# A change to a kernel

A Trainium2 kernel in raw Bass. Each change is traced through the code before it is run; then its result is given, and at the end why.

## The kernel

This version passes the check below. Parts that the changes do not touch are left out, as marked.

~~~python
from contextlib import ExitStack, contextmanager
import numpy as np
import concourse.bass as bass
# ... lines 4 to 9 stand in the diff
AX = mybir.AxisListType.X
P = 128
B, S, D = 16, 64, 128
NTOK = B * S
NT = NTOK // P
HALF = NTOK // 2
TH = NT // 2
H, HD = 16, 8
FF = 512
NC = FF // P
NP1, N1 = 8, 64
NE, HID = 8, 384
HC = HID // P
NPAR = 14 + 2 * NC
ROUND = 1.5 * 2.0**23
# ... lines 25 to 28 left out
        self.current, self.past, self.stage = [], [], 0
    def sb(self, name, shape, dt=F32):
        self.buf[name] = self.stack.enter_context(self.nc.sbuf_tensor(name, [P, *shape], dt))
        return self.buf[name]
    def __getitem__(self, name):
        return self.buf[name]
def stage_semaphores(nc, ch, *names):
    sems = [nc.alloc_semaphore(f"{n}_{ch.stage}") for n in names]
    ch.current += sems
    return sems
@contextmanager
def stage_block(nc, ch):
    if ch.past:
        nc.clear_and_free_semaphores(ch.past)
    with nc.Block() as block:
        yield block
    ch.past, ch.current = ch.current, []
    ch.stage += 1
def tile_cols(t, n=P):
    return bass.ds(t * n, n)
def load_inputs(nc, ch, ins, cst):
    def line(v):
        return v.rearrange("(a n) -> a n", a=1)
# ... lines 52 to 178 stand in the diff
    with ExitStack() as st:
        stats_done, agg_done, var_done, root_done, normed, turned, stored = stage_semaphores(
            nc, ch, "stats_done", "agg_done", "var_done", "root_done", "normed", "turned", "stored")
        block = st.enter_context(stage_block(nc, ch))
        @block.vector
        def _(dve):
            for t in range(NT):
                dve.bn_stats(ch["stats"][:, t, :], src[:, t, :]).then_inc(stats_done, 1)
# ... lines 187 to 190 left out
            if rms:
                dve.tensor_tensor(var[:, :], mv[:, :, 0], mv[:, :, 0], ALU.mult).then_inc(var_done, 1)
                dve.wait_ge(var_done, 1)
                dve.scalar_tensor_tensor(out=var[:, :], in0=var[:, :], scalar=eps, in1=mv[:, :, 1], op0=ALU.add,
                                         op1=ALU.add).then_inc(var_done, 1)
# ... lines 196 to 206 left out
        def _(pool):
            pool.wait_ge(var_done, 2)
            pool.tensor_tensor(rstd[:, :], var[:, :], ch["minus_half"][:, :], ALU.pow).then_inc(root_done, 1)
        if featT is not None:
            @block.tensor
            def _(pe):
                for half in range(2):
                    for i in range(TH):
                        t = half * TH + i
                        pe.wait_ge(normed, t + 1)
                        mm = pe.transpose(psum[:, half, i * P:(i + 1) * P], dst[:, t, :], ch["identf"][:, :])
                    mm.then_inc(turned, 1)
            @block.scalar
            def _(act):
                for half in range(2):
                    act.wait_ge(turned, half + 1)
                    cols = featT[:, half * HALF:(half + 1) * HALF]
                    scale = par[:, gain:gain + 1] if gain is not None else 1.0
                    bias = par[:, shift:shift + 1] if shift is not None else 0.0
                    act.activation(cols, psum[:, half, :], ACT.Identity, scale=scale, bias=bias).then_inc(stored, 1)
                act.wait_ge(stored, 2)
        if out is not None:
            @block.sync
            def _(sp):
                rows = out.rearrange("(t b) s d -> (b s) t d", b=2)
                for half in range(2):
                    sp.wait_ge(normed, TH * (half + 1))
                    sp.dma_start(rows[:, half * TH:(half + 1) * TH, :], dst[:, half * TH:(half + 1) * TH, :])\
                        .then_inc(stored, 16)
                sp.wait_ge(stored, 32)
def small_qkv(nc, ch, wq, wk, wv, srcq, srckv, bias=False, rotated=None):
    psum, par = ch["psum"], ch["params"]
# ... lines 239 to 241 left out
    with ExitStack() as st:
        qk_done, qk_kept, v_done, v_kept, rot_done, rot_kept, mixed, mixed_k = stage_semaphores(
            nc, ch, "qk_done", "qk_kept", "v_done", "v_kept", "rot_done", "rot_kept", "mixed", "mixed_k")
        block = st.enter_context(stage_block(nc, ch))
# ... lines 246 to 256 left out
        def _(pe):
            four(pe, (wq, wk), qk_done)
            for half in range(2):
                for i in range(TH):
                    mm = pe.matmul(psum[:, 4 + half, i * P:(i + 1) * P], srckv[:, tile_cols(half * TH + i)], wv,
                                   start=True, stop=True)
                mm.then_inc(v_done, 1)
            if rotated is not None:
                four(pe, rotated, rot_done, qk_kept)
        @block.scalar
        def _(act):
            for n in range(4):
                act.wait_ge(qk_done, n + 1)
                act.activation(QK[n // 2][:, n % 2, :], psum[:, n, :], ACT.Identity,
                               bias=par[:, 10 + n:11 + n] if bias else 0.0).then_inc(qk_kept, 1)
# ... lines 272 to 278 left out
        def _(dve):
# ... lines 280 to 284 left out
                    dve.tensor_tensor(v, p, ch["rows"][:, 0, :].unsqueeze(1).to_broadcast([P, TH, D]), ALU.add)\
# ... lines 286 to 288 left out
            if rotated is not None:
                for n in range(4):
# ... lines 291 to 293 left out
                    dve.tensor_tensor(x, x, ch["cos"][:, :].unsqueeze(1).to_broadcast([P, NT, S]), ALU.mult)\
# ... lines 295 to 297 left out
                    dve.tensor_tensor(x, x, r, ALU.add).then_inc(mixed, 1)
                dve.wait_ge(mixed, 8)
            dve.wait_ge(v_kept, 2)
        if rotated is not None:
            @block.gpsimd
            def _(pool):
                for n in range(4):
                    r = ch["rot"][:, n, :].rearrange("p (t s) -> p t s", s=S)
# ... lines 306 to 312 stand in the diff
    pad, AT = ch["pad"], ch["AT"]
    with ExitStack() as st:
        (keys_spread, query_placed, scores_done, max_done, pad_max, centred, exp_done, pad_done, sum_done, sum_pad,
         inverse_done, probs_done, turned, turned_kept, values_placed, pv_done, out_kept) = stage_semaphores(
# ... lines 317 to 319 left out
        block = st.enter_context(stage_block(nc, ch))
        def rounds(eng, before, step):
            before()
            step(0, 0)
            with eng.Fori(0, NT // 2 - 2) as i:
                step(2 * i + 1, 1)
                step(2 * i + 2, 0)
            for t in range(NT - 3, NT):
# ... lines 328 to 333 stand in the diff
                pool.wait_ge(scores_done, t + 1)
                k = ch["KP"][:, :, tile_cols(t, S)]
                pool.tensor_tensor(Kx[:, s, :, :, :], k.unsqueeze(2).to_broadcast([P, 2, 8, S]),
                                   ch["head_of"][:, :].unsqueeze(1).unsqueeze(3).to_broadcast([P, 2, 8, S]),
                                   ALU.mult).then_inc(keys_spread, 1)
            def normalise(t, s):
                pool.wait_ge(inverse_done, t + 1)
                pool.wait_ge(turned, t + 1)
# ... lines 342 to 344 left out
            def before():
                pool.sem_inc(probs_done, 2)
# ... lines 347 to 355 left out
        def _(act):
            def place_query(t, s):
                act.wait_ge(scores_done, t + 1)
                for b in range(2):
                    rows = slice(64 * b, 64 * b + 64)
                    act.activation(Qd[rows, s, :, 64 * b:64 * b + 64], ch["QP"][rows, :, tile_cols(t, S)], ACT.Copy)\
                        .then_inc(query_placed, 1)
            def place_values(t, s):
                act.wait_ge(pv_done, t + 1)
                for b in range(2):
                    for odd in range(2):
                        src = ch["V"][64 * b:64 * b + 64, bass.ds(t, 1), :].rearrange(
                            "p a (g m o d) -> p (a g) m o d", g=4, m=2, o=2)[:, :, :, odd, :]
                        dst = Vd[64 * odd:64 * odd + 64, s, b, :, :].rearrange("p g (a d) -> p g a d", d=HD)
# ... lines 370 to 486 left out
def project_add(nc, ch, wo, dst, adds, featT=None, feat_bias=None):
    psum, AT = ch["psum"], ch["AT"]
# ... lines 489 to 491 left out
        block = st.enter_context(stage_block(nc, ch))
# ... lines 493 to 520 left out
            def _(act):
                for half in range(2):
                    act.wait_ge(feat_done, half + 1)
                    act.activation(featT[:, half * HALF:(half + 1) * HALF], psum[:, 2 + half, :], ACT.Identity,
                                   bias=ch["params"][:, feat_bias:feat_bias + 1]).then_inc(feat_kept, 1)
                act.wait_ge(feat_kept, 2)
def inner_steps(nc, ch, steps=8, dt=0.1):
    psum, xs, ctx = ch["psum"], ch["XT"], ch["LT"]
# ... lines 529 to 535 left out
        block = st.enter_context(stage_block(nc, ch))
# ... lines 537 to 539 left out
        def _(pe):
            with pe.Fori(0, steps) as i:
                for h in range(2):
                    pe.wait_ge(tanh_done[h], i + 1)
                    pe.matmul(psum[:, h, :], ch["wctx"][:, :], half_of(ctx, h), start=True, stop=False)
                    pe.wait_ge(state_done[h], i + 1)
                    pe.matmul(psum[:, h, :], ch["wx"][:, :], half_of(xs, h), start=False, stop=True)\
                        .then_inc(pre_done[h], 1)
        @block.scalar
        def _(act):
            def parts(h, i):
                act.wait_ge(state_done[h], i + 1)
                act.wait_ge(drift_done[h], i + 1)
                act.activation(slowed[:, h, :], w[:, h, :], ACT.Copy, scale=1.0 - dt).then_inc(parts_done[h], 1)
                act.activation(pulled[:, h, :], half_of(xs, h), ACT.Copy, scale=dt * dt).then_inc(parts_done[h], 1)
# ... lines 555 to 596 left out
def turn_add(nc, ch, featT, dst, add):
    psum = ch["psum"]
    with ExitStack() as st:
        turned, added = stage_semaphores(nc, ch, "turned", "added")
        block = st.enter_context(stage_block(nc, ch))
        @block.tensor
        def _(pe):
            for half in range(2):
                for i in range(TH):
                    mm = pe.transpose(psum[:, half, i * P:(i + 1) * P], featT[:, tile_cols(half * TH + i)],
                                      ch["identf"][:, :])
                mm.then_inc(turned, 1)
        @block.vector
        def _(dve):
            for half in range(2):
                dve.wait_ge(turned, half + 1)
                cols = slice(half * TH, (half + 1) * TH)
                dve.tensor_tensor(dst[:, cols, :], psum[:, half, :].rearrange("p (t d) -> p t d", d=D),
                                  add[:, cols, :], ALU.add).then_inc(added, 1)
            dve.wait_ge(added, 2)
def gelu_mlp(nc, ch, x0, x2, dst):
    psum, XT = ch["psum"], ch["XT"]
    with ExitStack() as st:
# ... lines 620 to 654 stand in the diff
                cols = slice(half * TH, (half + 1) * TH)
# ... lines 656 to 661 stand in the diff
    dve.tensor_scalar(tmp, tmp, ROUND + 127.0, ROUND - 128.0, ALU.min, ALU.max).then_inc(chain, 1)
    dve.wait_ge(chain, at + 2)
    return dve.tensor_scalar(dst, tmp, -ROUND, None, ALU.add)
def quantized_ffn(nc, ch, x, dst):
    psum, identf, identb = ch["psum"], ch["identf"], ch["identb"]
    wT = ch["wternT"]
    w1T, w2T = wT[:, 0, :], wT[:, 1, :].rearrange("p (c d) -> p c d", d=D)
    with ExitStack() as st:
        def sb(n, shape, dt=F32):
            return st.enter_context(nc.sbuf_tensor(n, [P, *shape], dt))
# ... lines 672 to 677 left out
        (chain, x_quantized, x_turned, x_kept, rows_done, rows_kept, hid_done, grid_done, centre_done, conv_done,
         silu_done, h_turned, h_quantized, hq_turned, hq_kept, down_done, added) = stage_semaphores(
# ... lines 680 to 682 left out
        block = st.enter_context(stage_block(nc, ch))
# ... lines 684 to 691 left out
        def _(dve):
            n = 0
            def own(ins):
                nonlocal n
                ins.then_inc(chain, 1)
                n += 1
                dve.wait_ge(chain, n)
# ... lines 699 to 702 left out
            own(dve.tensor_scalar(back[:, 0, :], amax[:, 0, :], ch["wmean"][:, 0:1], 1.0 / 127.0, ALU.mult, ALU.mult))
# ... lines 704 to 733 left out
                own(dve.tensor_scalar(back[:, 1, t:t + 1], amax[:, 1, t:t + 1], ch["wmean"][:, 1:2], 1.0 / 127.0,
                                      ALU.mult, ALU.mult))
# ... lines 736 to 814 left out
def wide_attention(nc, ch, w_qkv, w_o, dst):
    psum, XT = ch["psum"], ch["XT"]
    Pr, PT, mx, den, rden = (ch[n] for n in ("Pr", "PT", "mx", "den", "rden"))
    with ExitStack() as st:
        def sb(n, shape):
            return st.enter_context(nc.sbuf_tensor(n, [P, *shape], F32))
        W, Wo = sb("W", [2, 3, 2, N1]), sb("Wo", [2, D])
        QK, Vp, ctx = sb("QK", [2, 2, NTOK]), sb("Vp", [2, 2, NT, N1]), sb("ctx", [2, NTOK])
        loaded = stage_semaphores(nc, ch, "loaded0", "loaded1")
# ... lines 824 to 830 left out
        block = st.enter_context(stage_block(nc, ch))
# ... lines 832 to 839 left out
        def _(sp):
            def load(j, s):
                sp.wait_ge(v_done, 2 * j + 2)
                for par in range(2):
                    h = 2 * j + par
                    sp.dma_start(W[:, s, :, par, :], w_qkv[bass.ds(h, 1)].rearrange("h a v n -> v (h a) n"))\
                        .then_inc(loaded[s], 16)
                sp.wait_ge(out_done, j + 1)
                sp.dma_start(Wo[:, s, :], w_o[bass.ds(j * P, P), :]).then_inc(loaded_out[s], 16)
            load(0, 0)
            load(1, 1)
            with sp.Fori(1, NP1 // 2) as i:
                load(2 * i, 0)
                load(2 * i + 1, 1)
# ... lines 854 to 969 left out
        def _(pool):
            def step(j, i, s, one, two):
                pool.wait_ge(inverse_done, j + 1)
                pool.tensor_tensor(Pr[:, s, :, :], Pr[:, s, :, :], rden[:, s, :].unsqueeze(2).to_broadcast([P, 16, S]),
                                   ALU.mult).then_inc(probs_done, 1)
            pairs(pool, lambda: None, step)
        @block.vector
        def _(dve):
# ... lines 978 to 987 left out
            def before():
                dve.sem_inc(centred, 1)
                dve.sem_inc(ctx_kept, 4)
                dve.sem_inc(added, 2)
                centre(0, 0)
            def step(j, i, s, one, two):
                dve.wait_ge(exp_done, j + 1)
                dve.tensor_reduce(den[:, s, :], Pr[:, s, :, :], AX, ALU.add).then_inc(sum_done, 1)
                dve.wait_ge(sum_done, j + 1)
                dve.reciprocal(rden[:, s, :], den[:, s, :]).then_inc(inverse_done, 1)
                dve.wait_ge(pv_done, j + 3)
                dve.wait_ge(out_done, j + 1)
                for half in range(2):
                    dve.tensor_copy(ctx[:, s, half * HALF:(half + 1) * HALF], psum[:, half, :])\
                        .then_inc(ctx_kept, 1)
                if one:
                    centre(j + 1, 1 - s)
                dve.wait_ge(out_done, j + 3)
                for half in range(2):
                    rows = dst[:, half * TH:(half + 1) * TH, :]
                    dve.wait_ge(added, 2 * j + half + 1)
# ... lines 1009 to 1071 stand in the diff
        def units(eng, step):
            with eng.Fori(0, NE // 2 - 1) as i:
                for k in range(4):
# ... lines 1075 to 1106 stand in the diff
                pe.wait_ge(added, 4 * u + 4)
                for i4 in range(TH):
                    for c in range(HC):
                        mm = pe.matmul(psum[:, 6 + k % 2, i4 * P:(i4 + 1) * P], prod[:, k % 2, c, tile_cols(i4)],
                                       Wd[:, s, c, :], start=(c == 0), stop=(c == HC - 1))
                mm.then_inc(down_done, 1)
            def step(u, i, k, ahead):
# ... lines 1114 to 1119 stand in the diff
        @block.scalar
        def _(act):
            def gate(u, k):
                for c in range(HC):
# ... lines 1124 to 1129 stand in the diff
        @block.vector
        def _(dve):
            def multiply(u, k):
                dve.wait_ge(down_done, u + 1)
                for c in range(HC):
                    dve.wait_ge(silu_done, 3 * u + c + 4)
                    dve.wait_ge(up_done, 3 * u + c + 1)
                    dve.tensor_tensor(prod[:, k % 2, c, :], psum[:, HC + c, :], sg[:, c, :], ALU.mult)\
                        .then_inc(prod_done, 1)
            def add(u, i, k):
# ... lines 1140 to 1142 left out
                for i4 in range(TH):
                    t = half * TH + i4
                    dve.scalar_tensor_tensor(out=dst[:, t, :], in0=psum[:, 6 + half, i4 * P:(i4 + 1) * P],
                                             scalar=comb[:, t, bass.ds(2 * i + k // 2, 1)], in1=dst[:, t, :],
                                             op0=ALU.mult, op1=ALU.add).then_inc(added, 1)
            def step(u, i, k, ahead):
                if ahead:
# ... lines 1150 to 1155 stand in the diff
def decoder(nc, ins, cst, out):
    with ExitStack() as stack:
        ch = Chip(nc, stack)
        ch.buf["psum"] = stack.enter_context(nc.psum_tensor("psum", [P, 8, 512], F32))
# ... lines 1160 to 1179 left out
        ch.sb("identf", [P])
        ch.sb("identb", [P], BF16)
        ch.sb("ones", [P])
        ch.sb("causal", [S], BF16)
        ch.sb("causalf", [S])
        ch.sb("head_of", [8])
        ch.sb("iota8", [NE])
        ch.sb("cos", [S])
        ch.sb("sin", [S])
        ch.sb("wqkv0", [3 * D])
# ... lines 1190 to 1195 stand in the diff
        ch.sb("bw1", [NC, D])
        ch.sb("bw2", [FF])
        ch.sb("wtern", [2, FF], BF16)
        ch.sb("wternT", [2, FF], BF16)
        ch.sb("convw", [NC, 3])
        ch.sb("absum", [2])
        ch.sb("wmean", [2])
        ch.sb("winv", [2])
        ch.sb("ywo", [4, D])
        ch.sb("yw", [4 * D])
        ch.sb("mrot", [2, D])
        ch.sb("wrout", [NE])
        ch.sb("comb", [NT, NE])
        ch.sb("rows", [3, D])
        ch.sb("prow", [P])
        ch.sb("params", [NPAR])
        X, R, A, XT, CT, LT = (ch[n] for n in ("X", "R", "A", "XT", "CT", "LT"))
        load_inputs(nc, ch, ins, cst)
# ... lines 1214 to 1220 stand in the diff
        turn_add(nc, ch, XT, A, A)
        norm(nc, ch, A, R, XT, gain=4, shift=5)
        gelu_mlp(nc, ch, X, A, R)
        norm(nc, ch, R, X, XT)
        small_qkv(nc, ch, ch["xwq"][:, :], ch["xwkr"][:, 0, :], ch["xwkr"][:, 1, :], XT, CT)
        small_attention(nc, ch, zero_keys=2 * S)
# ... lines 1227 to 1232 left out
        yw = ch["yw"]
# ... lines 1234 to 1236 left out
        norm(nc, ch, R, X)
        norm(nc, ch, X, R, XT, gain=8, eps=1e-6, rms=True)
        small_qkv(nc, ch, ch["mwq"][:, :], ch["mwk"][:, :], ch["mwv"][:, :], XT, XT,
                  rotated=(ch["mrot"][:, 0, :], ch["mrot"][:, 1, :]))
# ... lines 1241 to 1251 stand in the diff
        block = st.enter_context(stage_block(nc, ch))
        @block.vector
        def _(dve):
            dve.tensor_tensor(dst[:, :, :], dst[:, :, :], add[:, :, :], ALU.add).then_inc(added, 1)
            dve.wait_ge(added, 1)
def constants():
# ... lines 1258 to 1261 left out
    return {
# ... lines 1263 to 1265 left out
        "iota8": np.tile(np.arange(NE, dtype=np.float32), (P, 1)),
# ... lines 1267 to 1269 left out
def kernel(**inputs):
# ... lines 1271 to 1275 left out
    arrays, ins, cst = {}, {}, {}
# ... lines 1277 to 1286 left out
~~~

## The check

Each version is built for the chip and then run in the instruction-level simulator with its race detector on. The run must end, and the outputs must be finite and agree with the reference within bounds. A version can fail by a data race, a semaphore race, a deadlock, NaN or inf, wrong values, a read of memory that it has not written, or a refusal by the build. The simulator fills memory that was never written with NaN and refuses most reads of bytes that still belong to an earlier tile.

## Change 1, to the kernel above

~~~diff
--- before.py
+++ after.py
@@ -4,6 +4,7 @@
 from concourse import mybir
 F32 = mybir.dt.float32
 BF16 = mybir.dt.bfloat16
+F32R = mybir.dt.float32r
 U32 = mybir.dt.uint32
 ALU = mybir.AluOpType
 ACT = mybir.ActivationFunctionType
@@ -52,127 +53,83 @@
     def row(v):
         return v.rearrange("(a n) -> a n", a=1).to_broadcast([P, v.shape[0]])
     prow = ch["prow"]
-    plain = [
+    first = [
         (ch["X"][:, :, :], ins["x"].rearrange("(t b) s d -> (b s) t d", b=2)),
         (ch["identf"][:, :], cst["identf"]),
-        (ch["A"][:, :, :], ins["ctx_1024"].rearrange("(t b) s d -> (b s) t d", b=2)),
+        (ch["wqkv0"][:, :], ins["L0_attn_qkv_w"]),
         (ch["causalf"][:, :], cst["causal"]), (ch["head_of"][:, :], cst["head_of"]),
-        (ch["cos"][:, :], cst["cos"]), (ch["sin"][:, :], cst["sin"]),
-        (ch["wqkv0"][:, :], ins["L0_attn_qkv_w"]), (ch["wo0"][:, :], ins["L0_attn_out_w"]),
+        (ch["rows"][:, 0, :], row(ins["L0_attn_qkv_b"][2 * D:3 * D])),
+    ]
+    for n, name in enumerate(["L0_attn_g_attn", "L0_attn_b_attn", "L0_attn_g1", "L0_attn_b1", "L0_attn_g2",
+                              "L0_attn_b2", "L0_attn_b_inl", "L0_attn_out_b", "L1_ffn_g1", "L1_ffn_g2"]):
+        first.append((prow[n:n + 1, :], line(ins[name])))
+    for n in range(4):
+        for b in range(2):
+            first.append((prow[10 + n:11 + n, 64 * b:64 * b + 64], line(ins["L0_attn_qkv_b"][64 * n:64 * n + 64])))
+    first.append((prow[14:14 + NC, :], ins["L0_attn_ff_b1"].rearrange("(c p) -> c p", p=P)))
+    first.append((prow[14 + NC:NPAR, :], ins["L0_ffn_conv_b"].rearrange("(c p) -> c p", p=P)))
+    later = [
+        (ch["wo0"][:, :], ins["L0_attn_out_w"]),
+        (ch["rows"][:, 1, :], row(ins["L0_attn_out_b"])),
         (ch["wctx"][:, :], ins["L0_attn_w_ctx"]), (ch["wx"][:, :], ins["L0_attn_w_x"]),
         (ch["ffw1"][:, :], ins["L0_attn_ff_w1"]),
         (ch["ffw2"][:, :, :], ins["L0_attn_ff_w2"].rearrange("(c p) d -> p c d", p=P)),
+        (ch["rows"][:, 2, :], row(ins["L0_attn_ff_b2"])),
+        (ch["C"][:, :, :], ins["ctx_1024"].rearrange("(t b) s d -> (b s) t d", b=2)),
         (ch["xwq"][:, :], ins["L0_xattn_Wq"]), (ch["xwkv"][:, :], ins["L0_xattn_Wkv"]),
         (ch["xwo"][:, :], ins["L0_xattn_Wo"]),
         (ch["bw1"][:, :, :], ins["L0_ffn_w1"].rearrange("(c p) d -> p c d", p=P)),
         (ch["bw2"][:, :], ins["L0_ffn_w2"]),
         (ch["convw"][:, :, :], ins["L0_ffn_conv_w"].rearrange("(c p) a k -> p c (a k)", p=P)),
+        (ch["cos"][:, :], cst["cos"]), (ch["sin"][:, :], cst["sin"]),
+        (ch["iota8"][:, :], cst["iota8"]),
         (ch["ywo"][:, 0, :], ins["L1_xattn_w_q"]), (ch["ywo"][:, 1, :], ins["L1_xattn_w_k"]),
         (ch["ywo"][:, 2, :], ins["L1_xattn_w_v"]), (ch["ywo"][:, 3, :], ins["L1_xattn_w_o"]),
         (ch["mwq"][:, :], ins["L1_ffn_wq"]), (ch["mwk"][:, :], ins["L1_ffn_wk"]),
         (ch["mwv"][:, :], ins["L1_ffn_wv"]), (ch["mwo"][:, :], ins["L1_ffn_wo"]),
         (ch["wrout"][:, :], ins["L1_ffn_w_router"]),
-        (ch["iota8"][:, :], cst["iota8"]),
-        (ch["rows"][:, 0, :], row(ins["L0_attn_qkv_b"][2 * D:3 * D])),
-        (ch["rows"][:, 1, :], row(ins["L0_attn_out_b"])),
-        (ch["rows"][:, 2, :], row(ins["L0_attn_ff_b2"])),
     ]
-    for n, name in enumerate(["L0_attn_g_attn", "L0_attn_b_attn", "L0_attn_g1", "L0_attn_b1", "L0_attn_g2",
-                              "L0_attn_b2", "L0_attn_b_inl", "L0_attn_out_b", "L1_ffn_g1", "L1_ffn_g2"]):
-        plain.append((prow[n:n + 1, :], line(ins[name])))
-    for n in range(4):
-        for b in range(2):
-            plain.append((prow[10 + n:11 + n, 64 * b:64 * b + 64], line(ins["L0_attn_qkv_b"][64 * n:64 * n + 64])))
-    plain.append((prow[14:14 + NC, :], ins["L0_attn_ff_b1"].rearrange("(c p) -> c p", p=P)))
-    plain.append((prow[14 + NC:NPAR, :], ins["L0_ffn_conv_b"].rearrange("(c p) -> c p", p=P)))
+    for e in range(2):
+        for n, name in enumerate(("L1_ffn_wg", "L1_ffn_wu")):
+            later.append((ch["We"][:, e, n * HID:(n + 1) * HID], ins[name][e]))
+        later.append((ch["Wd"][:, e, :, :], ins["L1_ffn_wd"][e].rearrange("(c p) d -> p c d", p=P)))
+    ch.arriving, ch.all_arrived = nc.alloc_semaphore("arriving"), 16 * len(later)
     with ExitStack() as st:
-        loaded, small_done, absum_done, total_done, scaled, ternary, turned, kept, ctx_turned, ones_set = stage_semaphores(
-            nc, ch, "loaded", "small_done", "absum_done", "total_done", "scaled", "ternary", "turned", "kept",
-            "ctx_turned", "ones_set")
+        loaded, small_done, ones_set, turned, kept = stage_semaphores(
+            nc, ch, "loaded", "small_done", "ones_set", "turned", "kept")
         psum = ch["psum"]
         block = st.enter_context(stage_block(nc, ch))
-        all_loaded = 16 * len(plain)
+        all_loaded = 16 * len(first)
         @block.sync
         def _(sp):
-            for dst, src in plain[0::2]:
+            for dst, src in first[0::2]:
                 sp.dma_start(dst, src).then_inc(loaded, 16)
+            for dst, src in later:
+                sp.dma_start(dst, src).then_inc(ch.arriving, 16)
         @block.gpsimd
         def _(pool):
             pool.memset(ch["minus_half"][:, :], -0.5).then_inc(small_done, 1)
             pool.memset(ch["Qd"][:, :, :, :], 0.0).then_inc(small_done, 1)
             pool.memset(ch["Vd"][:, :, :, :, :], 0.0).then_inc(small_done, 1)
-            pool.wait_ge(small_done, 3)
             pool.wait_ge(loaded, all_loaded)
-            for m in range(2):
-                pool.tensor_copy(ch["xwkr"][:, m, :].rearrange("p (h d) -> p h d", d=HD),
-                                 ch["xwkv"][:, m * HD:(m + 1) * HD].unsqueeze(1).to_broadcast([P, H, HD]))\
-                    .then_inc(small_done, 1)
-            for m, w in enumerate(("mwq", "mwk")):
-                src = ch[w][:, :].rearrange("p (h r d) -> p h r d", r=2, d=HD // 2)
-                dst = ch["mrot"][:, m, :].rearrange("p (h r d) -> p h r d", r=2, d=HD // 2)
-                pool.tensor_scalar(dst[:, :, 0, :], src[:, :, 1, :], -1.0, None, ALU.mult).then_inc(small_done, 1)
-                pool.tensor_copy(dst[:, :, 1, :], src[:, :, 0, :]).then_inc(small_done, 1)
-            pool.wait_ge(small_done, 9)
             pool.tensor_copy(ch["identb"][:, :], ch["identf"][:, :]).then_inc(small_done, 1)
             pool.tensor_copy(ch["causal"][:, :], ch["causalf"][:, :]).then_inc(small_done, 1)
-            pool.wait_ge(small_done, 11)
+            pool.wait_ge(small_done, 5)
         @block.scalar
         def _(act):
-            for dst, src in plain[1::2]:
+            for dst, src in first[1::2]:
                 act.dma_start(dst, src).then_inc(loaded, 16)
-            for half in range(2):
-                act.wait_ge(ctx_turned, half + 1)
-                act.activation(ch["CT"][:, half * HALF:(half + 1) * HALF], psum[:, half, :], ACT.Copy).then_inc(kept, 1)
-            act.wait_ge(ctx_turned, 3)
-            act.activation(ch["yw"][:, :], psum[:, 2, :], ACT.Copy).then_inc(kept, 1)
-            act.wait_ge(ctx_turned, 4)
+            act.wait_ge(turned, 1)
             act.activation(ch["params"][:, :], psum[:, 6, 0:NPAR], ACT.Copy).then_inc(kept, 1)
-            act.wait_ge(kept, 4)
+            act.wait_ge(kept, 1)
         @block.vector
         def _(dve):
             dve.memset(ch["ones"][:, :], 1.0).then_inc(ones_set, 1)
-            dve.wait_ge(loaded, all_loaded)
-            dve.tensor_reduce(ch["absum"][:, 0:1], ch["bw1"][:, :, :].rearrange("p c d -> p (c d)"), AX, ALU.add,
-                              apply_absolute_value=True).then_inc(absum_done, 1)
-            dve.tensor_reduce(ch["absum"][:, 1:2], ch["bw2"][:, :], AX, ALU.add,
-                              apply_absolute_value=True).then_inc(absum_done, 1)
-            dve.wait_ge(total_done, 1)
-            dve.tensor_scalar(ch["wmean"][:, :], psum[:, 3, 0:2], 1.0 / (FF * D), 1e-5, ALU.mult, ALU.max)\
-                .then_inc(scaled, 1)
-            dve.wait_ge(scaled, 1)
-            dve.reciprocal(ch["winv"][:, :], ch["wmean"][:, :]).then_inc(scaled, 1)
-            dve.wait_ge(scaled, 2)
-            for m, w in enumerate((ch["bw1"][:, :, :].rearrange("p c d -> p (c d)"), ch["bw2"][:, :])):
-                dve.tensor_scalar(w, w, ch["winv"][:, m:m + 1], ROUND, ALU.mult, ALU.add).then_inc(scaled, 1)
-                dve.wait_ge(scaled, 3 + 2 * m)
-                dve.tensor_scalar(w, w, -ROUND, 1.0, ALU.add, ALU.min).then_inc(scaled, 1)
-                dve.wait_ge(scaled, 4 + 2 * m)
-                dve.tensor_scalar(ch["wtern"][:, m, :], w, -1.0, None, ALU.max).then_inc(ternary, 1)
-            dve.wait_ge(turned, 1)
-            for m in range(2):
-                dve.tensor_copy(ch["wternT"][:, m, :], psum[:, 4 + m, 0:FF // 2].bitcast(BF16)).then_inc(ternary, 1)
-            dve.wait_ge(ternary, 4)
+            dve.wait_ge(ones_set, 1)
         @block.tensor
         def _(pe):
             pe.wait_ge(loaded, all_loaded)
-            for half in range(2):
-                for i in range(TH):
-                    mm = pe.transpose(psum[:, half, i * P:(i + 1) * P], ch["A"][:, half * TH + i, :], ch["identf"][:, :])
-                mm.then_inc(ctx_turned, 1)
-            for i in range(4):
-                mm = pe.transpose(psum[:, 2, i * P:(i + 1) * P], ch["ywo"][:, i, :], ch["identf"][:, :])
-            mm.then_inc(ctx_turned, 1)
-            pe.transpose(psum[:, 6, 0:NPAR], prow[0:NPAR, :], ch["identf"][0:NPAR, 0:NPAR]).then_inc(ctx_turned, 1)
-            pe.wait_ge(absum_done, 2)
-            pe.wait_ge(ones_set, 1)
-            pe.matmul(psum[:, 3, 0:2], ch["ones"][:, :], ch["absum"][:, :], start=True, stop=True).then_inc(total_done, 1)
-            pe.wait_ge(ternary, 2)
-            pe.wait_ge(small_done, 10)
-            for m in range(2):
-                for c in range(NC):
-                    mm = pe.transpose(psum[:, 4 + m, c * 64:(c + 1) * 64].bitcast(BF16),
-                                      ch["wtern"][:, m, c * P:(c + 1) * P], ch["identb"][:, :])
-            mm.then_inc(turned, 1)
+            pe.transpose(psum[:, 6, 0:NPAR], prow[0:NPAR, :], ch["identf"][0:NPAR, 0:NPAR]).then_inc(turned, 1)
 def norm(nc, ch, src, dst, featT=None, gain=None, shift=None, eps=1e-5, rms=False, out=None):
     psum, par = ch["psum"], ch["params"]
     mv, rstd, var = ch["mv"], ch["rstd"], ch["var"]
@@ -306,7 +263,7 @@
                     pool.wait_ge(rot_kept, n + 1)
                     pool.tensor_tensor(r, r, ch["sin"][:, :].unsqueeze(1).to_broadcast([P, NT, S]), ALU.mult)\
                         .then_inc(mixed_k, 1)
-def small_attention(nc, ch, causal=False, zero_keys=0):
+def small_attention(nc, ch, causal=False, zero_keys=0, arrivals=False):
     psum = ch["psum"]
     scale = float(HD) ** -0.5
     Qd, Kx, Vd, Pr, Pn, PT, mx, den, rden = (ch[n] for n in ("Qd", "Kx", "Vd", "Pr", "Pn", "PT", "mx", "den", "rden"))
@@ -328,6 +285,10 @@
                 step(t, t % 2)
         def has(t, ahead):
             return not isinstance(t, int) or 0 <= t + ahead < NT
+        if arrivals:
+            @block.sync
+            def _(sp):
+                sp.wait_ge(ch.arriving, ch.all_arrived)
         @block.gpsimd
         def _(pool):
             def spread_keys(t, s):
@@ -620,35 +581,90 @@
         hidden = st.enter_context(nc.sbuf_tensor("hidden", [P, NC, NTOK], F32))
         up_done, gelu_done, down_done, rest_done, added = stage_semaphores(
             nc, ch, "up_done", "gelu_done", "down_done", "rest_done", "added")
+        absum_done, total_done, scaled, ternary, ctx_turned, ctx_kept, yw_turned, ternary_turned, ready, prepared, w_high = \
+            stage_semaphores(nc, ch, "absum_done", "total_done", "scaled", "ternary", "ctx_turned", "ctx_kept",
+                             "yw_turned", "ternary_turned", "ready", "prepared", "w_high")
         block = st.enter_context(stage_block(nc, ch))
         @block.tensor
         def _(pe):
-            for half in range(2):
+            def up(half):
                 for c in range(NC):
                     if half:
                         pe.wait_ge(gelu_done, c + 1)
                     pe.matmul(psum[:, c, :], ch["ffw1"][:, c * P:(c + 1) * P], XT[:, half * HALF:(half + 1) * HALF],
                               start=True, stop=True).then_inc(up_done, 1)
-            for half in range(2):
+            def down(half):
                 pe.wait_ge(gelu_done, NC * (half + 1))
                 for i in range(TH):
                     for c in range(NC):
                         mm = pe.matmul(psum[:, 4 + half, i * P:(i + 1) * P], hidden[:, c, tile_cols(half * TH + i)],
                                        ch["ffw2"][:, c, :], start=(c == 0), stop=(c == NC - 1))
                 mm.then_inc(down_done, 1)
+            up(0)
+            for half in range(2):
+                for i in range(TH):
+                    mm = pe.transpose(psum[:, 6 + half, i * P:(i + 1) * P], ch["C"][:, half * TH + i, :],
+                                      ch["identf"][:, :])
+                mm.then_inc(ctx_turned, 1)
+            pe.wait_ge(absum_done, 2)
+            pe.matmul(psum[:, 5, 0:2], ch["ones"][:, :], ch["absum"][:, :], start=True, stop=True).then_inc(total_done, 1)
+            up(1)
+            pe.wait_ge(ctx_kept, 1)
+            for i in range(4):
+                mm = pe.transpose(psum[:, 6, i * P:(i + 1) * P], ch["ywo"][:, i, :], ch["identf"][:, :])
+            mm.then_inc(yw_turned, 1)
+            down(0)
+            pe.wait_ge(ternary, 2)
+            pe.wait_ge(ctx_kept, 2)
+            for m in range(2):
+                for c in range(NC):
+                    at = m * FF // 2 + c * 64
+                    mm = pe.transpose(psum[:, 7, at:at + 64].bitcast(BF16), ch["wtern"][:, m, c * P:(c + 1) * P],
+                                      ch["identb"][:, :])
+            mm.then_inc(ternary_turned, 1)
+            pe.wait_ge(scaled, 1)
+            down(1)
         @block.scalar
         def _(act):
-            for n in range(2 * NC):
-                half, c = divmod(n, NC)
-                act.wait_ge(up_done, n + 1)
-                act.activation(hidden[:, c, half * HALF:(half + 1) * HALF], psum[:, c, :], ACT.Gelu,
-                               bias=ch["params"][:, 14 + c:15 + c]).then_inc(gelu_done, 1)
+            def gelu(half):
+                for c in range(NC):
+                    act.wait_ge(up_done, half * NC + c + 1)
+                    act.activation(hidden[:, c, half * HALF:(half + 1) * HALF], psum[:, c, :], ACT.Gelu,
+                                   bias=ch["params"][:, 14 + c:15 + c]).then_inc(gelu_done, 1)
+            gelu(0)
+            for half in range(2):
+                act.wait_ge(ctx_turned, half + 1)
+                act.activation(ch["CT"][:, half * HALF:(half + 1) * HALF], psum[:, 6 + half, :], ACT.Copy)\
+                    .then_inc(ctx_kept, 1)
+            gelu(1)
+            act.wait_ge(yw_turned, 1)
+            act.activation(ch["yw"][:, :], psum[:, 6, :], ACT.Copy).then_inc(ready, 1)
+            act.wait_ge(ternary_turned, 1)
+            act.activation(ch["wternT"][:, :, :].rearrange("p m f -> p (m f)"), psum[:, 7, :].bitcast(BF16), ACT.Copy)\
+                .then_inc(ready, 1)
+            act.wait_ge(ready, 2)
         @block.vector
         def _(dve):
+            w1, w2 = ch["bw1"][:, :, :].rearrange("p c d -> p (c d)"), ch["bw2"][:, :]
+            for m, w in enumerate((w1, w2)):
+                dve.tensor_reduce(ch["absum"][:, m:m + 1], w, AX, ALU.add, apply_absolute_value=True)\
+                    .then_inc(absum_done, 1)
             dve.tensor_tensor(dst[:, :, :], x0[:, :, :], x2[:, :, :], ALU.add).then_inc(rest_done, 1)
             dve.wait_ge(rest_done, 1)
             dve.tensor_tensor(dst[:, :, :], dst[:, :, :], ch["rows"][:, 2, :].unsqueeze(1).to_broadcast([P, NT, D]),
                               ALU.add).then_inc(rest_done, 1)
+            dve.wait_ge(total_done, 1)
+            dve.tensor_scalar(ch["wmean"][:, :], psum[:, 5, 0:2], 1.0 / (FF * D), 1e-5, ALU.mult, ALU.max)\
+                .then_inc(scaled, 1)
+            dve.wait_ge(scaled, 1)
+            dve.reciprocal(ch["winv"][:, :], ch["wmean"][:, :]).then_inc(scaled, 1)
+            dve.wait_ge(scaled, 2)
+            for m, w in enumerate((w1, w2)):
+                dve.tensor_scalar(w, w, ch["winv"][:, m:m + 1], ROUND, ALU.mult, ALU.add).then_inc(scaled, 1)
+                dve.wait_ge(scaled, 3 + 2 * m)
+                dve.tensor_scalar(w, w, -ROUND, 1.0, ALU.add, ALU.min).then_inc(scaled, 1)
+                dve.wait_ge(scaled, 4 + 2 * m)
+                dve.tensor_scalar(ch["wtern"][:, m, :], w, -1.0, None, ALU.max).then_inc(ternary, 1)
             dve.wait_ge(rest_done, 2)
             for half in range(2):
                 dve.wait_ge(down_done, half + 1)
@@ -656,6 +672,23 @@
                 dve.tensor_tensor(dst[:, cols, :], psum[:, 4 + half, :].rearrange("p (t d) -> p t d", d=D),
                                   dst[:, cols, :], ALU.add).then_inc(added, 1)
             dve.wait_ge(added, 2)
+        @block.gpsimd
+        def _(pool):
+            for m in range(2):
+                pool.tensor_copy(ch["xwkr"][:, m, :].rearrange("p (h d) -> p h d", d=HD),
+                                 ch["xwkv"][:, m * HD:(m + 1) * HD].unsqueeze(1).to_broadcast([P, H, HD]))\
+                    .then_inc(prepared, 1)
+            for m, w in enumerate(("mwq", "mwk")):
+                src = ch[w][:, :].rearrange("p (h r d) -> p h r d", r=2, d=HD // 2)
+                turned = ch["mrot"][:, m, :].rearrange("p (h r d) -> p h r d", r=2, d=HD // 2)
+                pool.tensor_scalar(turned[:, :, 0, :], src[:, :, 1, :], -1.0, None, ALU.mult).then_inc(prepared, 1)
+                pool.tensor_copy(turned[:, :, 1, :], src[:, :, 0, :]).then_inc(prepared, 1)
+            for e in range(2):
+                pool.tensor_copy(ch["WH"][:, e, :], ch["We"][:, e, :]).then_inc(w_high, 1)
+                pool.wait_ge(w_high, e + 1)
+                pool.tensor_tensor(ch["WL"][:, e, :], ch["We"][:, e, :], ch["WH"][:, e, :].bitcast(F32), ALU.subtract)\
+                    .then_inc(prepared, 1)
+            pool.wait_ge(prepared, 8)
 def quantize(dve, chain, at, dst, src, tmp, scale, clipped=True):
     dve.tensor_scalar(tmp, src, scale, ROUND, ALU.mult, ALU.add).then_inc(chain, 1)
     dve.wait_ge(chain, at + 1)
@@ -1009,63 +1042,25 @@
                     dve.tensor_tensor(rows, psum[:, 6 + half, :].rearrange("p (t d) -> p t d", d=D), rows, ALU.add)\
                         .then_inc(added, 1)
             pairs(dve, before, step)
-def route(nc, ch):
-    psum, XT, iota = ch["psum"], ch["XT"], ch["iota8"]
+def split_product(pe, out, lhs, rhs, start=True, stop=True):
+    (lhs_high, lhs_low), (rhs_high, rhs_low) = lhs, rhs
+    pe.matmul(out, lhs_high, rhs_high, start=start, stop=False)
+    pe.matmul(out, lhs_high, rhs_low, start=False, stop=False)
+    return pe.matmul(out, lhs_low, rhs_high, start=False, stop=stop)
+def experts(nc, ch, wg, wu, wd, dst):
+    psum, XT, comb = ch["psum"], ch["XT"], ch["comb"]
+    W, Wd, WH, WL = ch["We"], ch["Wd"], ch["WH"], ch["WL"]
     with ExitStack() as st:
         def sb(n, shape, dt=F32):
-            return st.enter_context(nc.sbuf_tensor(n, [P, *shape], dt))
+            return st.enter_context(nc.sbuf_tensor(f"{n}_{ch.stage}", [P, *shape], dt))
+        XH, XL = sb("XH", [NTOK], F32R), sb("XL", [NTOK], F32R)
+        rows = (XH, XL)
+        sg, prod = sb("sg", [HC, HALF]), sb("prod", [2, HC, HALF])
         prob, top, at, atf = sb("prob", [NT, NE]), sb("top", [NT, 8]), sb("at", [NT, 8], U32), sb("atf", [NT, 8])
-        hi, total, pick = sb("hi", [NT]), sb("total", [NT]), sb("pick", [2, NT, NE])
+        hi, total, pick, iota = sb("hi", [NT]), sb("total", [NT]), sb("pick", [2, NT, NE]), ch["iota8"]
+        loaded = stage_semaphores(nc, ch, "loaded0", "loaded1")
         logits_done, chain, exp_done = stage_semaphores(nc, ch, "logits_done", "chain", "exp_done")
-        block = st.enter_context(stage_block(nc, ch))
-        @block.tensor
-        def _(pe):
-            for t in range(NT):
-                mm = pe.matmul(psum[:, 0, t * NE:(t + 1) * NE], XT[:, tile_cols(t)], ch["wrout"][:, :], start=True,
-                               stop=True)
-            mm.then_inc(logits_done, 1)
-        @block.scalar
-        def _(act):
-            act.wait_ge(chain, 2)
-            act.activation(prob[:, :, :], prob[:, :, :], ACT.Exp).then_inc(exp_done, 1)
-        @block.vector
-        def _(dve):
-            n = 0
-            def own(*ins):
-                nonlocal n
-                for x in ins:
-                    x.then_inc(chain, 1)
-                n += len(ins)
-                dve.wait_ge(chain, n)
-            def wide(a):
-                return a.unsqueeze(2).to_broadcast([P, NT, NE])
-            dve.wait_ge(logits_done, 1)
-            logits = psum[:, 0, 0:NT * NE].rearrange("p (t e) -> p t e", e=NE)
-            own(dve.tensor_reduce(hi[:, :], logits, AX, ALU.max))
-            own(dve.tensor_tensor(prob[:, :, :], logits, wide(hi[:, :]), ALU.subtract))
-            dve.wait_ge(exp_done, 1)
-            own(dve.tensor_reduce(total[:, :], prob[:, :, :], AX, ALU.add))
-            own(dve.reciprocal(total[:, :], total[:, :]))
-            own(dve.tensor_tensor(prob[:, :, :], prob[:, :, :], wide(total[:, :]), ALU.mult))
-            own(*[dve.max(top[:, t, :], prob[:, t, :]) for t in range(NT)])
-            own(*[dve.max_index(at[:, t, :], top[:, t, :], prob[:, t, :]) for t in range(NT)])
-            own(dve.tensor_copy(atf[:, :, :], at[:, :, :]))
-            own(dve.tensor_tensor(total[:, :], top[:, :, 0], top[:, :, 1], ALU.add))
-            own(dve.reciprocal(total[:, :], total[:, :]))
-            for k in range(2):
-                own(dve.tensor_tensor(pick[:, k, :, :], wide(atf[:, :, k]),
-                                      iota[:, :].unsqueeze(1).to_broadcast([P, NT, NE]), ALU.is_equal))
-                own(dve.tensor_tensor(pick[:, k, :, :], pick[:, k, :, :], wide(top[:, :, k]), ALU.mult))
-            own(dve.tensor_tensor(pick[:, 0, :, :], pick[:, 0, :, :], pick[:, 1, :, :], ALU.add))
-            own(dve.tensor_tensor(ch["comb"][:, :, :], pick[:, 0, :, :], wide(total[:, :]), ALU.mult))
-def experts(nc, ch, wg, wu, wd, dst):
-    psum, XT, comb = ch["psum"], ch["XT"], ch["comb"]
-    with ExitStack() as st:
-        def sb(n, shape):
-            return st.enter_context(nc.sbuf_tensor(n, [P, *shape], F32))
-        Wg, Wu, Wd = sb("Wg", [2, HID]), sb("Wu", [2, HID]), sb("Wd", [2, HC, D])
-        sg, prod = sb("sg", [HC, HALF]), sb("prod", [2, HC, HALF])
-        loaded = stage_semaphores(nc, ch, "loaded0", "loaded1")
+        w_high, w_low, x_high, x_low = stage_semaphores(nc, ch, "w_high", "w_low", "x_high", "x_low")
         gate_done, up_done, silu_done, prod_done, down_done, added = stage_semaphores(
             nc, ch, "gate_done", "up_done", "silu_done", "prod_done", "down_done", "added")
         block = st.enter_context(stage_block(nc, ch))
@@ -1075,32 +1070,46 @@
                     step(4 * i + k, i, k, True)
             for k in range(4):
                 step(2 * NE - 4 + k, NE // 2 - 1, k, k < 3)
+        def parts(high, low, *at):
+            return high[at], low[at]
         @block.sync
         def _(sp):
             def load(e, s):
-                sp.dma_start(Wg[:, s, :].unsqueeze(1), wg[bass.ds(e, 1)].rearrange("e d n -> d e n")).then_inc(loaded[s], 16)
-                sp.dma_start(Wu[:, s, :].unsqueeze(1), wu[bass.ds(e, 1)].rearrange("e d n -> d e n")).then_inc(loaded[s], 16)
+                for n, w in enumerate((wg, wu)):
+                    sp.dma_start(W[:, s, n * HID:(n + 1) * HID].unsqueeze(1),
+                                 w[bass.ds(e, 1)].rearrange("e d n -> d e n")).then_inc(loaded[s], 16)
                 sp.dma_start(Wd[:, s, :, :], wd[bass.ds(e, 1)].rearrange("e (c p) d -> p (e c) d", p=P))\
                     .then_inc(loaded[s], 16)
-            load(0, 0)
-            load(1, 1)
             with sp.Fori(1, NE // 2) as i:
                 for s in range(2):
                     sp.wait_ge(down_done, 4 * i + 2 * s)
                     load(2 * i + s, s)
+        @block.gpsimd
+        def _(pool):
+            def split(i, s):
+                pool.wait_ge(loaded[s], 48 * i)
+                pool.tensor_tensor(WH[:, s, :], W[:, s, :], ch["ones"][:, 0:1].to_broadcast([P, 2 * HID]), ALU.mult).then_inc(w_high, 1)
+                pool.wait_ge(w_high, 2 * i + s + 1)
+                pool.tensor_tensor(WL[:, s, :], W[:, s, :], WH[:, s, :].bitcast(F32), ALU.subtract).then_inc(w_low, 1)
+            pool.sem_inc(w_high, 2)
+            pool.sem_inc(w_low, 2)
+            with pool.Fori(1, NE // 2) as i:
+                split(i, 0)
+                split(i, 1)
         @block.tensor
         def _(pe):
             def up(u, i, k):
                 s, half = (k // 2) % 2, k % 2
-                pe.wait_ge(loaded[s], 48 * i + 48)
-                rhs = XT[:, half * HALF:(half + 1) * HALF]
+                pe.wait_ge(x_low, half + 1)
+                pe.wait_ge(w_low, 2 * i + s + 1)
+                rhs = parts(*rows, slice(None), slice(half * HALF, (half + 1) * HALF))
                 for c in range(HC):
+                    gate = parts(WH, WL, slice(None), s, slice(c * P, (c + 1) * P))
+                    lift = parts(WH, WL, slice(None), s, slice(HID + c * P, HID + (c + 1) * P))
                     pe.wait_ge(silu_done, 3 * u + c + 1)
-                    pe.matmul(psum[:, c, :], Wg[:, s, c * P:(c + 1) * P], rhs, start=True, stop=True)\
-                        .then_inc(gate_done, 1)
+                    split_product(pe, psum[:, c, :], gate, rhs).then_inc(gate_done, 1)
                     pe.wait_ge(prod_done, 3 * u + c + 1)
-                    pe.matmul(psum[:, HC + c, :], Wu[:, s, c * P:(c + 1) * P], rhs, start=True, stop=True)\
-                        .then_inc(up_done, 1)
+                    split_product(pe, psum[:, HC + c, :], lift, rhs).then_inc(up_done, 1)
             def down(u, k):
                 s = k // 2
                 pe.wait_ge(prod_done, 3 * u + 6)
@@ -1114,6 +1123,10 @@
                 if ahead:
                     up(u + 1, i + (k + 1) // 4, (k + 1) % 4)
                 down(u, k)
+            for t in range(NT):
+                mm = pe.matmul(psum[:, 7, t * NE:(t + 1) * NE], XT[:, tile_cols(t)], ch["wrout"][:, :], start=True,
+                               stop=True)
+            mm.then_inc(logits_done, 1)
             pe.sem_inc(down_done, 2)
             up(0, 0, 0)
             units(pe, step)
@@ -1124,6 +1137,11 @@
                     act.wait_ge(gate_done, 3 * u + c + 1)
                     act.wait_ge(prod_done, 3 * u + c + 1)
                     act.activation(sg[:, c, :], psum[:, c, :], ACT.Silu).then_inc(silu_done, 1)
+            for half in range(2):
+                cols = slice(half * HALF, (half + 1) * HALF)
+                act.activation(XH[:, cols], XT[:, cols], ACT.Copy).then_inc(x_high, 1)
+            act.wait_ge(chain, 2)
+            act.activation(prob[:, :, :], prob[:, :, :], ACT.Exp).then_inc(exp_done, 1)
             act.sem_inc(silu_done, 3)
             gate(0, 0)
             units(act, lambda u, i, k, ahead: gate(u + 1, (k + 1) % 4) if ahead else None)
@@ -1150,6 +1168,38 @@
                     multiply(u + 1, (k + 1) % 4)
                 add(u, i, k)
             dve.sem_inc(prod_done, 3)
+            for half in range(2):
+                cols = slice(half * HALF, (half + 1) * HALF)
+                dve.wait_ge(x_high, half + 1)
+                dve.tensor_tensor(XL[:, cols], XT[:, cols], XH[:, cols].bitcast(F32), ALU.subtract).then_inc(x_low, 1)
+            n = 0
+            def own(*ins):
+                nonlocal n
+                for x in ins:
+                    x.then_inc(chain, 1)
+                n += len(ins)
+                dve.wait_ge(chain, n)
+            def wide(a):
+                return a.unsqueeze(2).to_broadcast([P, NT, NE])
+            dve.wait_ge(logits_done, 1)
+            logits = psum[:, 7, 0:NT * NE].rearrange("p (t e) -> p t e", e=NE)
+            own(dve.tensor_reduce(hi[:, :], logits, AX, ALU.max))
+            own(dve.tensor_tensor(prob[:, :, :], logits, wide(hi[:, :]), ALU.subtract))
+            dve.wait_ge(exp_done, 1)
+            own(dve.tensor_reduce(total[:, :], prob[:, :, :], AX, ALU.add))
+            own(dve.reciprocal(total[:, :], total[:, :]))
+            own(dve.tensor_tensor(prob[:, :, :], prob[:, :, :], wide(total[:, :]), ALU.mult))
+            own(*[dve.max(top[:, t, :], prob[:, t, :]) for t in range(NT)])
+            own(*[dve.max_index(at[:, t, :], top[:, t, :], prob[:, t, :]) for t in range(NT)])
+            own(dve.tensor_copy(atf[:, :, :], at[:, :, :]))
+            own(dve.tensor_tensor(total[:, :], top[:, :, 0], top[:, :, 1], ALU.add))
+            own(dve.reciprocal(total[:, :], total[:, :]))
+            for k in range(2):
+                own(dve.tensor_tensor(pick[:, k, :, :], wide(atf[:, :, k]),
+                                      iota[:, :].unsqueeze(1).to_broadcast([P, NT, NE]), ALU.is_equal))
+                own(dve.tensor_tensor(pick[:, k, :, :], pick[:, k, :, :], wide(top[:, :, k]), ALU.mult))
+            own(dve.tensor_tensor(pick[:, 0, :, :], pick[:, 0, :, :], pick[:, 1, :, :], ALU.add))
+            own(dve.tensor_tensor(comb[:, :, :], pick[:, 0, :, :], wide(total[:, :]), ALU.mult))
             dve.sem_inc(added, 8)
             multiply(0, 0)
             units(dve, step)
@@ -1190,6 +1240,11 @@
         for name in ("wo0", "wctx", "wx", "xwq", "xwo", "mwq", "mwk", "mwv", "mwo"):
             ch.sb(name, [D])
         ch.sb("xwkv", [2 * HD])
+        ch.sb("C", [NT, D])
+        ch.sb("We", [2, 2 * HID])
+        ch.sb("Wd", [2, HC, D])
+        ch.sb("WH", [2, 2 * HID], F32R)
+        ch.sb("WL", [2, 2 * HID], F32R)
         ch.sb("xwkr", [2, D])
         ch.sb("ffw1", [FF])
         ch.sb("ffw2", [NC, D])
@@ -1214,7 +1269,7 @@
         w = ch["wqkv0"]
         norm(nc, ch, X, R, XT, gain=0, shift=1)
         small_qkv(nc, ch, w[:, 0:D], w[:, D:2 * D], w[:, 2 * D:3 * D], XT, XT, bias=True)
-        small_attention(nc, ch, causal=True)
+        small_attention(nc, ch, causal=True, arrivals=True)
         project_add(nc, ch, ch["wo0"][:, :], A, [X, ch["rows"][:, 1, :]], featT=LT, feat_bias=7)
         norm(nc, ch, A, R, XT, gain=2, shift=3)
         inner_steps(nc, ch)
@@ -1241,11 +1296,10 @@
         small_attention(nc, ch, causal=True)
         project_add(nc, ch, ch["mwo"][:, :], R, [X])
         norm(nc, ch, R, A, XT, gain=9, eps=1e-6, rms=True)
-        route(nc, ch)
         experts(nc, ch, ins["L1_ffn_wg"], ins["L1_ffn_wu"], ins["L1_ffn_wd"], R)
         sum_rows(nc, ch, R, X)
         norm(nc, ch, R, X, out=out)
-        nc.clear_and_free_semaphores(ch.past)
+        nc.clear_and_free_semaphores(ch.past + [ch.arriving])
 def sum_rows(nc, ch, dst, add):
     with ExitStack() as st:
         (added,) = stage_semaphores(nc, ch, "added")
~~~

### Trace

1. The diff in order.
- Imports: `F32R`.
- `load_inputs`: `plain` becomes `first` (on `loaded`) and `later` (on `ch.arriving`). Context goes to `C` instead of `A`. Expert weights 0 and 1 go to `We` and `Wd`. Weight preparation and its PE, ACT, DVE and Pool work are removed.
- `small_attention`: an SP wait on `arriving`.
- `gelu_mlp`: context, `ywo` and ternary turns in banks 6 and 7. Semaphores `absum_done` to `w_high`. A Pool block fills `xwkr`, `mrot`, `WH`, `WL`.
- `route` is merged into `experts`, its logits moving from bank 0 to bank 7. Matmuls become three float32r products. Pool splits the weights.
- `decoder`: new buffers, `arrivals=True`, `arriving` freed last.

2. Does the wait on `arriving` match its increments? `later` holds 26 listed transfers (wo0, rows 1, wctx, wx, ffw1, ffw2, rows 2, C, three xattn, bw1, bw2, convw, cos, sin, iota8, four ywo, four m-weights, wrout) plus 2·3 for the experts: 32, so 512. All are issued by SP with 16 each and the wait takes the full total, so no partial count is used. The Trainium skill's DMA page says only the full increment means landed.

3. Is anything from `later` read before that wait? The stages between are `norm` (params, minus_half, identf), `small_qkv` with bias (`wqkv0`, `rows[:, 0]`, params) and the first attention (`head_of`, `causal`, `Qd`, `Vd`). These are in `first`, are made from it in the load block, or are memset. The first `rotated` user, which reads `cos`, runs much later. `rows[:, 1]` and `wo0` are first read in `project_add`, after the attention block closes. `arriving` is not in `ch.current`, so the stage clears leave it alone. It is freed only at the end.

4. The shortened load block: `small_done` gets 3 + 2 = 5 and Pool waits for 5. PE waits for all of `first`, turns `prow` into bank 6 and increments `turned`; ACT waits 1 and then `kept` 1. DVE waits on `ones_set`. `CT`, `yw`, `wternT`, `wmean`, `xwkr`, `mrot` lose their writers here; each gets one in `gelu_mlp`, before cross attention, the quantized FFN and the later attentions.

5. `gelu_mlp`, PE order: up(0) fills banks 0 to 3, with `up_done` 4. Context turns fill banks 6 and 7. The total goes to bank 5. up(1) reuses banks 0 to 3, each after `gelu_done` c+1. ACT runs gelu(0) to 4, copies banks 6 and 7 (`ctx_kept` 1, 2), then gelu(1) on `up_done` 5 to 8. PE waits `ctx_kept` 1 before writing `ywo` to bank 6. down(0) needs `gelu_done` 4, using bank 4. Bank 7 is rewritten only after `ctx_kept` 2.

6. Can down(1) overwrite bank 5 while DVE reads the total? `pe.wait_ge(scaled, 1)` precedes it, and the first `scaled` increment is on the `tensor_scalar` that reads `psum[:, 5, 0:2]`. That read is complete.

7. Is there a cycle? PE at the total needs `absum_done` 2, DVE's first two instructions. DVE waits `total_done` before the ternary work and touches `down_done` only after that. PE waits `ternary` 2 after down(0), and DVE by then needs only `total_done`. ACT's `yw_turned` comes before any wait of PE on gelu(1). `scaled` steps 1, 2, 3, 4, 5, 6 match waits 3+2m and 4+2m. The cycle does not form.

8. Bank 7 layout: `at = m*256 + c*64` in fp32 columns, last slice 448 to 512. As bf16 this is m·512 + c·128, the order of the flattened `wternT`. The flat read is 1024 bf16, equal to 2·512. A bf16 transpose output of 128 unit-step elements starting on word boundaries lands in place by the PSUM page of the Trainium skill.

9. Pool in `gelu_mlp`: `prepared` gets 2 + 4 + 2 = 8, and the final wait is 8. `WL[e]` reads `WH[e]` after `w_high` e+1. All operands are SBUF. The float32r outputs are written as `F32R`, while the residual reads the rounded value through `.bitcast(F32)`. Three products keep all but the low-low term.

10. `experts`, weight slots. Slots 0 and 1 start filled and split; `sem_inc` sets `w_high` and `w_low` to 2. PE for expert 2i+s waits `w_low` ≥ 2i+s+1: experts 0, 1 pass at 1, 2; expert 2 needs 3, expert 7 needs 8. Pool at i=1..3 adds 6, ending at 8.

11. Is a slot rewritten too soon? For i=1, s=0, SP waits `down_done` ≥ 4, which is 2 plus units 0 and 1, so both halves of expert 0 are done, `Wd` included. Pool waits `loaded[0]` ≥ 48, three DMAs, then overwrites `WH[0]`; PE's reads of it precede unit 1's down. For i=2, `down_done` ≥ 8 means units 4 and 5 are done, and unit 4 had waited `w_low` 3, so Pool's read of `W[0]` is over. The last load, i=3, s=1, waits 14, units 0 to 11, experts up to 5. PE dropped its own `loaded` wait, but `w_low` follows Pool's wait on all three transfers, which covers `Wd`.

12. Do router logits in bank 7 collide with the down products? Unit 1 is the first to write bank 7 and waits `added` ≥ 8. `dve.sem_inc(added, 8)` stands after the last `own`, whose chain wait covers both logits reads and the `comb` write. Bank 6 for unit 0 is behind the same increment. The up products use banks 0 to 5 while DVE reads bank 7.

13. Startup: PE logits; ACT writes `XH` (`x_high` 1, 2) then waits `chain` 2; DVE writes `XL`, then chain 1, 2, then waits `exp_done`. ACT then adds 3 to `silu_done` and PE starts on it, with `x_low` 1 met. DVE finishes routing and `multiply(0, 0)` needs `down_done` 1, set to 2 by PE. It progresses. Unit 1 waits `x_low` 2.

14. Operands: `parts` indexes with a tuple of slices and the Python integer `s`. Each product is [128,128] by [128,512], one bank, both sides float32r. `start` is set only on the first of three and `stop` on the last. Tensor names carry the stage suffix.

15. Space: persistent growth is 4096 + 6144 + 3072 + 12288 = 25600 bytes; in `experts` 8192 for `XH`/`XL`, less 9216 of old local weights. Many sizes are left out, so no total can be formed.

16. No fault follows from the printed lines. The riskiest new access is Pool's rewrite of `WH[:, s]`, closed by `loaded[s]` behind `sp.wait_ge(down_done, 4 * i + 2 * s)`. What remains uncertain is the space and the builder's treatment of float32r. A pass is expected.

Verdict before the run: it passes the check (chance of passing: 77 in 100).

### Result

The version passed the check.

## Why change 1 passed

A near version failed with a semaphore race:

~~~text
SemaphoreRace: Activation (I-1459) waits for semaphore $125 ready_9 >= 2, which can be met by Pool (I-1445) (incremented it to 1), Pool (I-1446) (incremented it to 2) and also by Activation (I-1411) (incremented it to 9), Activation (I-1413) (incremented it to 10): on hardware the wait may pass after either.
~~~

From that version to this one:

~~~diff
--- before.py
+++ after.py
@@ -582,7 +582,7 @@
         up_done, gelu_done, down_done, rest_done, added = stage_semaphores(
             nc, ch, "up_done", "gelu_done", "down_done", "rest_done", "added")
-        absum_done, total_done, scaled, ternary, ctx_turned, ctx_kept, yw_turned, ternary_turned, ready, w_high = \
+        absum_done, total_done, scaled, ternary, ctx_turned, ctx_kept, yw_turned, ternary_turned, ready, prepared, w_high = \
             stage_semaphores(nc, ch, "absum_done", "total_done", "scaled", "ternary", "ctx_turned", "ctx_kept",
-                             "yw_turned", "ternary_turned", "ready", "w_high")
+                             "yw_turned", "ternary_turned", "ready", "prepared", "w_high")
         block = st.enter_context(stage_block(nc, ch))
         @block.tensor
@@ -678,16 +678,16 @@
                 pool.tensor_copy(ch["xwkr"][:, m, :].rearrange("p (h d) -> p h d", d=HD),
                                  ch["xwkv"][:, m * HD:(m + 1) * HD].unsqueeze(1).to_broadcast([P, H, HD]))\
-                    .then_inc(ready, 1)
+                    .then_inc(prepared, 1)
             for m, w in enumerate(("mwq", "mwk")):
                 src = ch[w][:, :].rearrange("p (h r d) -> p h r d", r=2, d=HD // 2)
                 turned = ch["mrot"][:, m, :].rearrange("p (h r d) -> p h r d", r=2, d=HD // 2)
-                pool.tensor_scalar(turned[:, :, 0, :], src[:, :, 1, :], -1.0, None, ALU.mult).then_inc(ready, 1)
-                pool.tensor_copy(turned[:, :, 1, :], src[:, :, 0, :]).then_inc(ready, 1)
+                pool.tensor_scalar(turned[:, :, 0, :], src[:, :, 1, :], -1.0, None, ALU.mult).then_inc(prepared, 1)
+                pool.tensor_copy(turned[:, :, 1, :], src[:, :, 0, :]).then_inc(prepared, 1)
             for e in range(2):
                 pool.tensor_copy(ch["WH"][:, e, :], ch["We"][:, e, :]).then_inc(w_high, 1)
                 pool.wait_ge(w_high, e + 1)
                 pool.tensor_tensor(ch["WL"][:, e, :], ch["We"][:, e, :], ch["WH"][:, e, :].bitcast(F32), ALU.subtract)\
-                    .then_inc(ready, 1)
-            pool.wait_ge(ready, 10)
+                    .then_inc(prepared, 1)
+            pool.wait_ge(prepared, 8)
 def quantize(dve, chain, at, dst, src, tmp, scale, clipped=True):
     dve.tensor_scalar(tmp, src, scale, ROUND, ALU.mult, ALU.add).then_inc(chain, 1)
~~~

The easiest place to break is the end of `gelu_mlp`, where ACT and Pool both prepare later operands. ACT increments `ready` twice, on the copies into `yw` and `wternT`, and then waits with `act.wait_ge(ready, 2)`. Pool marks its work on `prepared`: two copies into `xwkr`, four writes to `mrot` and two to `WL`, so `pool.wait_ge(prepared, 8)` takes every increment. Each of the two waits is fed by one engine only, and takes its full count.

In the near version Pool's eight increments also went to `ready`. ACT's wait for 2 could then be met by Pool I-1445 and I-1446 with neither ACT copy complete, or by ACT I-1411 and I-1413, which in the reported order brought it to 9 and 10. The message names exactly these pairs. Pool's own wait for 10 needed all ten increments, so it is not the one reported. The deciding rule comes from the message: a wait that different increments can meet may pass after either, when the increments it did not count are ordered neither after the wait nor after those it counted. The lines ending in `.then_inc(prepared, 1)` remove the second source. The result settles that the checker finds no such race here. What the near version's early pass would have damaged on a chip was not run.

The trace in hindsight. The forecast was right. Step 9 counts `prepared` as 2 + 4 + 2 = 8 against the wait of 8, which closes Pool's side. No step counts `ready` or says that ACT alone feeds it, so the separation that the near version lacked was only half examined. The counts of 32 transfers and 512, of `w_low` ending at 8, and of 25600 bytes recount correctly. Step 15 left space open because sizes are left out, and step 16 left float32r open; the pass settles both for the build and the simulator only.

To carry over. When a change adds work on a second engine to a block, list for each wait every engine that increments its semaphore, and check that a threshold below the total cannot be met by the other engine's increments that are ordered neither after the wait nor after the increments it counts.
